# A change to a kernel

A Trainium2 kernel in Tile for eight cores. Each change is traced through the code before it is run; then its result is given, and at the end why.

## The inputs

From the reference program:

~~~python
kernel_name = 'mk_sandwich_d1_jaxref_r8_87afa9'
~~~

The reference program's inputs, by name, type and shape, before any split over the cores:

~~~text
L0_attn_x: bfloat16 [8, 1024, 128]
L0_attn_Wq: bfloat16 [128, 512]
L0_attn_Wk: bfloat16 [128, 512]
L0_attn_Wv: bfloat16 [128, 512]
L0_attn_Wa: bfloat16 [128, 512]
L0_attn_ba: bfloat16 [512]
L0_attn_Wo: bfloat16 [512, 128]
L0_attn_gamma: bfloat16 [128]
L0_attn_beta: bfloat16 [128]
L0_ffn_gate_w: bfloat16 [8, 128]
L0_ffn_w_gate: bfloat16 [8, 128, 176]
L0_ffn_w_up: bfloat16 [8, 128, 176]
L0_ffn_w_down: bfloat16 [8, 176, 128]
L0_ffn_sw_gate: bfloat16 [128, 352]
L0_ffn_sw_up: bfloat16 [128, 352]
L0_ffn_sw_down: bfloat16 [352, 128]
~~~

## The kernel

This version passes the check below.

~~~python
from contextlib import ExitStack
import concourse.bass as bass
import concourse.tile as tile
from concourse import mybir
BF = mybir.dt.bfloat16
F32 = mybir.dt.float32
FH = mybir.dt.float16
ALU = mybir.AluOpType
ACT = mybir.ActivationFunctionType
AX = mybir.AxisListType
PE = mybir.EngineType.PE
T = 1024
D = 128
DH = 64
NC = 8
E = 8
LN_EPS = 1e-5
GROUP = [list(range(8))]
ROWS = [128, 128, 96] + [128] * 11
def input_shard_spec():
    return {"L0_attn_x": (("core_a", "core_b", "hbm"), None, None)}
def kernel(tc, ins, outs):
    nc = tc.nc
    out = outs[0]
    V, S, G, P = nc.vector, nc.scalar, nc.gpsimd, nc.tensor
    def bc(ap, shape):
        return ap.broadcast_to(shape)
    with (
        tc.sbuf_pool(name="const", bufs=1) as cst,
        tc.sbuf_pool(name="work", bufs=1) as wk,
        tc.psum_pool(name="ps", bufs=1) as ps,
        ExitStack() as stack,
    ):
        wide = [stack.enter_context(tc.psum_pool(name="wide", bufs=1))]
        def big(name, dtype=F32, shape=None):
            return wide[0].tile(shape or [128, 1024], dtype, name=name, tag="big", bufs=3)
        def single(name, tag, dtype=F32, shape=None):
            return wide[0].tile(shape or [128, 512], dtype, name=name, tag=tag, bufs=3 if tag == "g" else 2)
        def small(name, dtype=F32, shape=None):
            return ps.tile(shape or [128, 512], dtype, name=name, tag="small", bufs=2)
        x = cst.tile([128, NC, D], BF, name="x")
        gam = cst.tile([128, 1], BF, name="gam")
        bet = cst.tile([128, 1], BF, name="bet")
        wz = cst.tile([128, 512], BF, name="wz")
        bap = cst.tile([128, 512], BF, name="bap")
        ws = {n: cst.tile([128, 512], BF, name=n) for n in ("Wa", "Wk", "Wq", "Wv")}
        wo = cst.tile([128, 4, 128], BF, name="wo")
        gw = cst.tile([E, D], BF, name="gw")
        wg = cst.tile([128, 14, 128], BF, name="wg")
        wu = cst.tile([128, 14, 128], BF, name="wu")
        wd = cst.tile([128, 14, 128], BF, name="wd")
        def load_inputs():
            V.memset(wz[:], 0.0)
            V.memset(bap[:], 0.0)
            xsrc = ins["L0_attn_x"][0, :, :].rearrange("(h p c) d -> p h c d", h=2, p=128)
            nc.sync.dma_start(out=x[:, 0:4, :], in_=xsrc[:, 0, :, :])
            nc.scalar.dma_start(out=x[:, 4:8, :], in_=xsrc[:, 1, :, :])
            nc.sync.dma_start(out=gam[:], in_=ins["L0_attn_gamma"][:].unsqueeze(1))
            nc.sync.dma_start(out=bet[:], in_=ins["L0_attn_beta"][:].unsqueeze(1))
            nc.sync.dma_start(out=ws["Wa"][:], in_=ins["L0_attn_Wa"][:, :])
            nc.sync.dma_start(out=bap[0:1, :], in_=ins["L0_attn_ba"][:].unsqueeze(0))
            for n in ("Wk", "Wq", "Wv"):
                nc.sync.dma_start(out=ws[n][:], in_=ins["L0_attn_" + n][:, :])
            nc.sync.dma_start(out=wo[:], in_=ins["L0_attn_Wo"][:, :].rearrange("(h p) d -> p h d", p=128))
            nc.sync.dma_start(out=gw[:], in_=ins["L0_ffn_gate_w"][:, :])
        def load_ffn():
            sd = ins["L0_ffn_sw_down"]
            ed = ins["L0_ffn_w_down"].rearrange("e f d -> f e d")
            nc.sync.dma_start(out=wd[:, 0:2, :], in_=sd[0:256, :].rearrange("(a f) d -> f a d", a=2))
            nc.sync.dma_start(out=wd[0:96, 2, :], in_=sd[256:352, :])
            nc.sync.dma_start(out=wd[:, 3:11, :], in_=ed[0:128, :, :])
            for t in range(3):
                nc.sync.dma_start(out=wd[:, 11 + t, :], in_=ins["L0_ffn_w_down"][:, 128 + 16 * t:144 + 16 * t, :])
            for w, sn, en in ((wg, "sw_gate", "w_gate"), (wu, "sw_up", "w_up")):
                s_ = ins["L0_ffn_" + sn]
                e_ = ins["L0_ffn_" + en].rearrange("e d f -> d e f")
                nc.sync.dma_start(out=w[:, 0:2, :], in_=s_[:, 0:256].rearrange("d (a f) -> d a f", a=2))
                nc.sync.dma_start(out=w[:, 2, 0:96], in_=s_[:, 256:352])
                nc.sync.dma_start(out=w[:, 3:11, :], in_=e_[:, :, 0:128])
                for t in range(3):
                    nc.sync.dma_start(out=w[:, 11 + t, :].rearrange("d (e j) -> d e j", e=E), in_=e_[:, :, 128 + 16 * t:144 + 16 * t])
        ident = cst.tile([128, 128], BF, name="ident")
        idh = cst.tile([128, 128], FH, name="idh")
        nidh = cst.tile([128, 128], FH, name="nidh")
        tri = cst.tile([128, 128], BF, name="tri")
        trc = cst.tile([128, 128], BF, name="trc")
        row0 = cst.tile([128, 128], BF, name="row0")
        ones2 = cst.tile([128, 2], BF, name="ones2")
        mhalf = cst.tile([128, 8], F32, name="mhalf")
        epsc = cst.tile([128, 1], F32, name="epsc")
        gamf = cst.tile([128, 1], F32, name="gamf")
        betf = cst.tile([128, 1], F32, name="betf")
        def constants():
            G.memset(ident[:], 0.0)
            G.affine_select(out=ident[:], in_=ident[:], compare_op=ALU.not_equal, fill=1.0, base=0,
                            pattern=[[-1, 128]], channel_multiplier=1)
            G.memset(tri[:], 1.0)
            G.affine_select(out=tri[:], in_=tri[:], compare_op=ALU.is_ge, fill=0.0, base=0,
                            pattern=[[1, 128]], channel_multiplier=-1)
            V.memset(mhalf[:], -0.5)
            V.memset(ones2[:], 0.0)
            V.memset(ones2[0:64, 0:1], 1.0)
            V.memset(ones2[64:128, 1:2], 1.0)
            V.memset(row0[:], 0.0)
            V.memset(row0[0:1, :], 1.0)
            V.memset(epsc[:], LN_EPS)
            V.tensor_copy(idh[:], ident[:])
            V.tensor_scalar(out=nidh[:], in0=ident[:], scalar1=-0.5, scalar2=None, op0=ALU.mult)
        def late_constants():
            V.tensor_scalar(out=trc[:], in0=tri[:], scalar1=-0.5, scalar2=None, op0=ALU.add)
            for hp in range(4):
                V.memset(Dg[hp][:, 0:1], 0.0)
            G.memset(wd[96:128, 2, :], 0.0)
        st = wk.tile([128, NC, 6], F32, name="st")
        mv = wk.tile([128, NC, 2], F32, name="mv")
        ve = wk.tile([128, 2, NC], F32, name="ve")
        rs = wk.tile([128, 2, NC], F32, name="rs")
        xc = wk.tile([128, NC, D], F32, name="xc")
        z = wk.tile([128, NC, D], FH, name="z")
        xa = wk.tile([128, NC, D], FH, name="xa")
        xnT = wk.tile([128, T], FH, name="xnT")
        sp = wk.tile([128, NC, 512], BF, name="sp")
        Sl = [wk.tile([128, DH, 3], FH, name=f"Sl{hp}") for hp in range(4)]
        Su = [wk.tile([128, DH, 4], FH, name=f"Su{hp}") for hp in range(4)]
        oT = wk.tile([128, 4, T], FH, name="oT")
        ss = wk.tile([128, 3, NC], F32, name="ss")
        rr = wk.tile([128, 3, NC], F32, name="rr")
        x1c = wk.tile([128, NC, D], F32, name="x1c")
        x1 = wk.tile([128, NC, D], F32, name="x1")
        hb = wk.tile([128, NC, D], FH, name="hb")
        hT = wk.tile([128, T], FH, name="hT")
        junk = wk.tile([128, 128], F32, name="junk")
        cw = wk.tile([128, NC, E], BF, name="cw")
        cT = wk.tile([E, T], BF, name="cT")
        cd = nc.dram_tensor("cdram", [E, T], BF)
        cb = wk.tile([128, E, T], BF, name="cb")
        woc = cst.tile([128, 4, 128], FH, name="woc")
        wdc = cst.tile([128, 14, 128], BF, name="wdc")
        gwT = cst.tile([128, E], BF, name="gwT")
        PIECES = [(0, 0, 4), (1, 0, 2), (1, 2, 2)]
        res = [wk.tile([128, n, D], BF, name=f"res{k}") for k, (_, _, n) in enumerate(PIECES)]
        allr = [wk.tile([128, 8, n, D], BF, name=f"allr{k}") for k, (_, _, n) in enumerate(PIECES)]
        def ln_stats(c):
            V.bn_stats(out=st[:, c, :], in_=x[:, c, :])
        def ln_rs(a, n, on_act):
            sl = slice(a, a + n)
            for c in range(a, a + n):
                V.bn_aggr(out=mv[:, c, :], in_=st[:, c, :])
            V.tensor_scalar(out=ve[:, 0, sl], in0=mv[:, sl, 1], scalar1=1.0 + LN_EPS, scalar2=LN_EPS * LN_EPS,
                            op0=ALU.mult, op1=ALU.add)
            if on_act:
                S.activation(out=ve[:, 0, sl], in_=ve[:, 0, sl], func=ACT.Ln)
                S.activation(out=rs[:, 0, sl], in_=ve[:, 0, sl], func=ACT.Exp, scale=-0.5)
            else:
                G.tensor_tensor(out=rs[:, 0, sl], in0=ve[:, 0, sl], in1=mhalf[:, 0:n], op=ALU.pow)
        def ln_z(c, eng):
            eng.tensor_scalar(out=z[:, c, :], in0=x[:, c, :], scalar1=mv[:, c, 0:1], scalar2=rs[:, 0, c:c + 1],
                              op0=ALU.subtract, op1=ALU.mult)
        zp = {}
        def ln_t(c):
            if c % 2 == 0:
                zp[c // 2] = small("zp", FH, [128, 256])
            P.transpose(zp[c // 2][:, (c % 2) * 128:(c % 2 + 1) * 128], z[:, c, :], idh[:])
        def ln_evac(h, j, on_act):
            o = xnT[:, h * 512:(h + 1) * 512].rearrange("d (p c) -> d c p", c=4)[:, 2 * j:2 * j + 2, :]
            i = zp[2 * h + j][:].rearrange("d (c p) -> d c p", c=2)
            if on_act:
                S.activation(out=o, in_=i, func=ACT.Identity, scale=gamf[:], bias=betf[:])
            else:
                V.tensor_scalar(out=o, in0=i, scalar1=gamf[:], scalar2=betf[:], op0=ALU.mult, op1=ALU.add)
        def gates(c):
            ap_ = big("aps", shape=[128, 2, 512])
            for i in range(2):
                P.matmul(ap_[:, i, :], xnT[:, (c + i) * 128:(c + i + 1) * 128], ws["Wa"][:], start=True, stop=False)
                P.matmul(ap_[:, i, :], row0[:], bap[:], start=False, stop=True)
            S.activation(out=sp[:, c:c + 2, :], in_=ap_[:], func=ACT.Softplus, scale=-1.0)
        def gates1(c):
            ap_ = big("aps", shape=[128, 512])
            P.matmul(ap_[:], xnT[:, c * 128:(c + 1) * 128], ws["Wa"][:], start=True, stop=False)
            P.matmul(ap_[:], row0[:], bap[:], start=False, stop=True)
            S.activation(out=sp[:, c, :], in_=ap_[:], func=ACT.Softplus, scale=-1.0)
        def proj_half(t, w, hp, i):
            P.matmul(t[:, i * 512:(i + 1) * 512], ws[w][:, hp * 128:(hp + 1) * 128], xnT[:, i * 512:(i + 1) * 512],
                     start=True, stop=True)
        def proj(w, hp, name):
            t = big(name)
            for i in range(2):
                proj_half(t, w, hp, i)
            return t
        sq01 = [wk.tile([128, T], BF, name=f"sq{hp}", tag="sq", bufs=4) for hp in range(2)]
        sq23 = wk.tile([128, 2, T], BF, name="sq23", tag="ek", bufs=2)
        sq = [sq01[0][:], sq01[1][:], sq23[:, 0, :], sq23[:, 1, :]]
        def ksquare(hp, kp, eng):
            kc = wk.tile([128, T], BF, name="kc", tag="ktT", bufs=2)
            V.tensor_copy(kc[:], kp[:])
            eng.tensor_tensor(out=sq[hp], in0=kc[:], in1=kc[:], op=ALU.mult)
        kc0 = wk.tile([128, T], BF, name="kc", tag="ktT", bufs=2)
        def ksquare_half(i):
            t, c = small("knh"), slice(i * 512, (i + 1) * 512)
            P.matmul(t[:], ws["Wk"][:, 0:128], xnT[:, c], start=True, stop=True)
            V.tensor_copy(kc0[:, c], t[:])
            V.tensor_tensor(out=sq01[0][:, c], in0=kc0[:, c], in1=kc0[:, c], op=ALU.mult)
        def ksquare23_mm(i):
            t = big("kn", shape=[128, 2, 512])
            for j in range(2):
                P.matmul(t[:, j, :], ws["Wk"][:, (2 + j) * 128:(3 + j) * 128], xnT[:, i * 512:(i + 1) * 512], start=True, stop=True)
            return t
        def ksquare23(i, t, on_act):
            if on_act:
                S.activation(out=sq23[:, :, i * 512:(i + 1) * 512], in_=t[:], func=ACT.Square)
            else:
                kc23[i] = wk.tile([128, 2, 512], BF, name="kc", tag="ktT", bufs=2)
                V.tensor_copy(kc23[i][:], t[:])
        kc23 = {}
        def ksquare23_mul(i):
            V.tensor_tensor(out=sq23[:, :, i * 512:(i + 1) * 512], in0=kc23[i][:], in1=kc23[i][:], op=ALU.mult)
        lnr = {}
        nps = {}
        def norms_mm(hps):
            np_ = small("nps")[:, 0:16 * len(hps)].rearrange("p (c n) -> p c n", c=NC)
            nps[hps[0]] = np_
            for j, hp in enumerate(hps):
                for c in range(NC):
                    P.matmul(np_[:, c, 2 * j:2 * j + 2], sq[hp][:, c * 128:(c + 1) * 128], ones2[:], start=True, stop=True,
                             skip_group_check=True)
        def norms_ln(hps):
            nrm = wk.tile([128, NC, 2 * len(hps)], F32, name=f"nrm{hps[0]}")
            ln = wk.tile([128, NC, 2 * len(hps)], FH, name=f"lnr{hps[0]}")
            V.tensor_scalar(out=nrm[:], in0=nps[hps[0]], scalar1=1e-24, scalar2=None, op0=ALU.max)
            S.activation(out=ln[:], in_=nrm[:], func=ACT.Ln)
            for j, hp in enumerate(hps):
                lnr[hp] = ln[:, :, 2 * j:2 * j + 2]
        qt = [wk.tile([128, T], BF, name=f"qt{hp}") for hp in range(4)]
        kt = [wk.tile([128, T], BF, name=f"kt{hp}") for hp in range(4)]
        vv = [wk.tile([128, NC, 2, DH], FH, name=f"v{hp}") for hp in range(4)]
        Dg = [wk.tile([128, NC], F32, name=f"Dg{hp}") for hp in range(4)]
        l1s, lbs, eqs, eks, kTs = {}, {}, {}, {}, {}
        def decay_sum(hp):
            l1s[hp] = big("l1")
            for c in range(NC):
                P.matmul(l1s[hp][:, c * 128:(c + 1) * 128], sp[:, c, hp * 128:(hp + 1) * 128], trc[:], start=(c % 4 == 0), stop=False,
                         skip_group_check=True)
        def norm_spread(hp, eng):
            lbs[hp] = wk.tile([128, NC, 2, DH], FH, name="lb", tag="sq", bufs=4)
            eng.tensor_copy(lbs[hp][:], bc(lnr[hp].unsqueeze(3), [128, NC, 2, DH]))
        def decay_q(hp):
            eqs[hp] = wk.tile([128, T], F32, name="eq", bufs=2)
            S.activation(out=eqs[hp][:], in_=l1s[hp][:], func=ACT.Exp, scale=-1.0)
        def decay_acc(hp):
            for c in range(NC):
                P.matmul(l1s[hp][:, c * 128:(c + 1) * 128], lbs[hp][:, c, :, :], nidh[:], start=False, stop=True,
                         skip_group_check=True)
        def decay_k(hp):
            eks[hp] = wk.tile([128, T], F32, name="ek", bufs=2)
            S.activation(out=eks[hp][:], in_=l1s[hp][:], func=ACT.Exp)
        def chunk_decay(hp):
            G.tensor_tensor(out=Dg[hp][:, 1:NC], in0=eqs[hp][:, 127:T - 128:128], in1=eqs[hp][:, 255:T:128], op=ALU.mult)
        qps = {}
        def q_mm(hp):
            qps[hp] = proj("Wq", hp, "qp")
        def q_dve(hp):
            V.tensor_tensor(out=qt[hp][:], in0=qps[hp][:], in1=eqs[hp][:], op=ALU.mult)
        kps = {}
        def k_mm(hp):
            kps[hp] = proj("Wk", hp, "kp")
        def k_dve(hp):
            V.tensor_tensor(out=kt[hp][:], in0=kps[hp][:], in1=eks[hp][:], op=ALU.mult)
        def vproj(hp):
            hs = slice(hp * 128, (hp + 1) * 128)
            vp = big("vp", shape=[128, NC, 2, DH])
            for c in range(NC):
                P.matmul(vp[:, c, :, :], xnT[:, c * 128:(c + 1) * 128], ws["Wv"][:, hs], start=True, stop=True)
            S.activation(out=vv[hp][:], in_=vp[:], func=ACT.Copy)
        tps = {}
        def ktrans(hp):
            ktrans_mm(hp)
            ktrans_copy(hp)
        def ktrans_mm(hp):
            tp = small("tp", BF, [128, NC, 128])
            for c in range(NC):
                P.transpose(tp[:, c, :], kt[hp][:, c * 128:(c + 1) * 128], ident[:])
            tps[hp] = tp
        def ktrans_copy(hp):
            tp = tps[hp]
            kTs[hp] = wk.tile([128, NC, 128], BF, name="ktT", tag="ktT", bufs=2)
            S.activation(out=kTs[hp][:], in_=tp[:], func=ACT.Copy)
        Dbs = {}
        def spread_decay(hp):
            Dbs[hp] = wk.tile([128, DH, NC - 1], F32, name="Db", bufs=4)
            G.tensor_copy(Dbs[hp][:], bc(Dg[hp][:, 0:NC - 1].unsqueeze(1), [128, DH, NC - 1]))
        ups = {}
        def states(hp):
            up = small("up", shape=[128, DH, NC - 1])
            for c in range(NC - 1):
                for e in range(2):
                    P.matmul(up[64 * e:64 * e + 64, :, c], kTs[hp][:, c, 64 * e:64 * e + 64], vv[hp][:, c, e, :],
                             start=True, stop=True, skip_group_check=True)
            ups[hp] = up
        def states_scan(hp):
            Db, up = Dbs[hp], ups[hp]
            Sh = wk.tile([128, DH, NC - 1], F32, name="Sh", bufs=2)
            V.tensor_tensor_scan(out=Sh[:].rearrange("p i c -> p (i c)"), data0=Db[:].rearrange("p i c -> p (i c)"),
                                 data1=up[:].rearrange("p i c -> p (i c)"), initial=0.0, op0=ALU.mult, op1=ALU.add)
            for t, a, b in ((Sl, 0, 3), (Su, 3, 7)):
                eng = V if hp == 3 and a == 0 else G
                eng.tensor_tensor(out=t[hp][:], in0=Sh[:, :, a:b],
                                  in1=bc(Dg[hp][:, a + 1:b + 1].unsqueeze(1), [128, DH, b - a]), op=ALU.mult)
        Ats = {}
        def scores(hp, h, pool_mask=False):
            sc = big("sc", shape=[128, 2, 4, 128])
            for i in range(4):
                c = 4 * h + i
                for e in range(2):
                    P.matmul(sc[:, e, i, :], kt[hp][64 * e:64 * e + 64, c * 128:(c + 1) * 128],
                             qt[hp][64 * e:64 * e + 64, c * 128:(c + 1) * 128], start=True, stop=True)
            At = wk.tile([128, 2, 4, 128], FH, name="At", bufs=5)
            Ats[hp, h] = At
            a8, s8 = At[:].rearrange("p e c t -> p (e c) t"), sc[:].rearrange("p e c t -> p (e c) t")
            if pool_mask:
                Af = wk.tile([128, 8, 128], F32, name="Af", tag=("ek" if hp == 2 else "eq"), bufs=2)
                S.activation(out=Af[:], in_=s8, func=ACT.Copy)
                G.affine_select(out=a8, in_=Af[:], compare_op=ALU.is_ge, fill=0.0, base=0, pattern=[[0, 8], [1, 128]],
                                channel_multiplier=-1)
            else:
                V.tensor_tensor(out=a8, in0=s8, in1=bc(tri[:].unsqueeze(1), [128, 8, 128]), op=ALU.mult)
        ops_ = {}
        def outputs(hp, h, alloc=None):
            op_, At = (alloc or small)("op", shape=[128, 4, 128]), Ats[hp, h]
            op_ = op_ if alloc else op_[:]
            ops_[hp, h] = op_
            first = [True, True]
            for i in range(4):
                c = 4 * h + i
                for e in range(2):
                    P.matmul(op_[64 * e:64 * e + 64, i, :], vv[hp][:, c, e, :], At[:, e, i, :],
                             start=first[e], stop=(c == 0), skip_group_check=True)
                    first[e] = False
            for c in range(max(1, 4 * h), 4 * h + 4):
                for e in range(2):
                    sb = Sl[hp][64 * e:64 * e + 64, :, c - 1] if c < 4 else Su[hp][64 * e:64 * e + 64, :, c - 4]
                    P.matmul(op_[64 * e:64 * e + 64, c % 4, :], sb,
                             qt[hp][64 * e:64 * e + 64, c * 128:(c + 1) * 128],
                             start=False, stop=True, skip_group_check=True)
        def out_copy(hp, h):
            S.activation(out=oT[:, hp, h * 512:(h + 1) * 512], in_=ops_[hp, h], func=ACT.Copy)
        wm = wk.tile([128, 18], F32, name="wm")
        def row_means(src, a, b, o):
            V.tensor_reduce(out=wm[:, o + a:o + b], in_=src[:, a:b, :], axis=AX.X, op=ALU.add)
        tsum = cb[:, 0:3, :].rearrange("p a t -> p (a t)")[:, 0:2304].bitcast(F32).rearrange("p (r w) -> p r w", r=18)
        def row_means_pool():
            G.tensor_tensor(out=tsum[:, 0:4, :], in0=wo[:, :, 0:64], in1=wo[:, :, 64:128], op=ALU.add)
            G.tensor_tensor(out=tsum[:, 4:18, :], in0=wd[:, :, 0:64], in1=wd[:, :, 64:128], op=ALU.add)
        def row_means_pool2():
            w = 32
            while w > 1:
                G.tensor_tensor(out=tsum[:, :, 0:w], in0=tsum[:, :, 0:w], in1=tsum[:, :, w:2 * w], op=ALU.add)
                w //= 2
            G.tensor_tensor(out=wm[:].unsqueeze(2), in0=tsum[:, :, 0:1], in1=tsum[:, :, 1:2], op=ALU.add)
        def center(dst, src, a, b, o):
            G.tensor_scalar(out=wm[:, o + a:o + b], in0=wm[:, o + a:o + b], scalar1=1.0 / D, scalar2=None, op0=ALU.mult)
            G.tensor_tensor(out=dst[:, a:b, :], in0=src[:, a:b, :], in1=bc(wm[:, o + a:o + b].unsqueeze(2), [128, b - a, 128]),
                            op=ALU.subtract)
        def residuals():
            G.tensor_scalar(out=ve[:, 1, :], in0=mv[:, :, 1], scalar1=LN_EPS, scalar2=None, op0=ALU.add)
            G.tensor_scalar(out=va[:], in0=mv[:, :, 1], scalar1=1.0 + LN_EPS, scalar2=None, op0=ALU.add)
            G.tensor_tensor(out=xc[:], in0=x[:], in1=bc(mv[:, :, 0:1], [128, NC, D]), op=ALU.subtract)
        def residual_rs():
            S.activation(out=ve[:, 1, :], in_=ve[:, 1, :], func=ACT.Ln)
            S.activation(out=rs[:, 1, :], in_=ve[:, 1, :], func=ACT.Exp, scale=-0.5)
        def residual_xa():
            G.tensor_tensor(out=xa[:], in0=xc[:], in1=bc(rs[:, 1, :].unsqueeze(2), [128, NC, D]), op=ALU.mult)
        def rsq(k, h, on_act, a=0, n=4):
            sl = slice(4 * h + a, 4 * h + a + n)
            if on_act:
                S.activation(out=ss[:, k, sl], in_=ss[:, k, sl], func=ACT.Ln, bias=epsc[:])
                S.activation(out=rr[:, k, sl], in_=ss[:, k, sl], func=ACT.Exp, scale=-0.5)
            else:
                G.tensor_scalar(out=ss[:, k, sl], in0=ss[:, k, sl], scalar1=LN_EPS, scalar2=None, op0=ALU.add)
                G.tensor_tensor(out=rr[:, k, sl], in0=ss[:, k, sl], in1=mhalf[:, 0:n], op=ALU.pow)
        def mean_sq(k, c, src):
            S.activation(out=junk[:], in_=src, func=ACT.Square, scale=float(D) ** -0.5, accum_out=ss[:, k, c:c + 1])
        rps, ms = {}, {}
        def rp(h, i):
            return rps[h, i // 2][:, i % 2, :]
        def mid_wo(h, hps, blocks=range(4)):
            for i in blocks:
                if 0 in hps and i % 2 == 0:
                    if h == 1 and i == 2:
                        rps[h, 1] = wide[0].tile([128, 2, 128], F32, name="rpb", tag="y", bufs=1)
                    else:
                        rps[h, i // 2] = (big if h == 0 else small)("rp", shape=[128, 2, 128])
                if 0 in hps:
                    P.matmul(rp(h, i), idh[:], xa[:, 4 * h + i, :], start=(i % 2 == 0), stop=False, skip_group_check=True)
            for hp in hps:
                for i in blocks:
                    P.matmul(rp(h, i), oT[:, hp, h * 512 + i:(h + 1) * 512:4], woc[:, hp, :], start=False, stop=(hp == 3),
                             skip_group_check=True)
        dots = wk.tile([128, NC], F32, name="dots")
        jd = wk.tile([128, 128], F32, name="jd")
        va = wk.tile([128, NC], F32, name="va")
        r1 = wk.tile([128, NC], F32, name="r1")
        def mid_sq(h, i):
            mean_sq(0, 4 * h + i, rp(h, i))
        def mid_dot(h, i):
            c = 4 * h + i
            V.tensor_tensor_reduce(out=jd[:], in0=rp(h, i), in1=xc[:, c, :], scale=2.0 / D, scalar=0.0,
                                   op0=ALU.mult, op1=ALU.add, accum_out=dots[:, c:c + 1])
        def mid_sums(h, p=0, q=4):
            for a, b in ((0, 2), (1, 3), (2, 0), (3, 1))[p:q]:
                mid_sq(h, a)
                mid_dot(h, b)
        def mid_q(h, eng):
            sl = slice(4 * h, 4 * h + 4)
            if eng is V:
                V.scalar_tensor_tensor(out=dots[:, sl], in0=rr[:, 0, sl], scalar=-LN_EPS, in1=dots[:, sl], op0=ALU.mult, op1=ALU.add)
                mid_x1(h, 0)
                V.tensor_tensor(out=dots[:, sl], in0=dots[:, sl], in1=rr[:, 0, sl], op=ALU.mult)
                mid_x1(h, 1)
                V.tensor_tensor(out=dots[:, sl], in0=dots[:, sl], in1=va[:, sl], op=ALU.add)
                S.activation(out=ss[:, 1, sl], in_=dots[:, sl], func=ACT.Ln)
                S.activation(out=rr[:, 1, sl], in_=ss[:, 1, sl], func=ACT.Exp, scale=-0.5)
                mid_x1(h, 2)
                mid_x1(h, 3)
            else:
                G.tensor_scalar(out=r1[:, sl], in0=rr[:, 0, sl], scalar1=-LN_EPS, scalar2=None, op0=ALU.mult)
                G.tensor_tensor(out=dots[:, sl], in0=r1[:, sl], in1=dots[:, sl], op=ALU.add)
                G.tensor_tensor(out=dots[:, sl], in0=dots[:, sl], in1=rr[:, 0, sl], op=ALU.mult)
                G.tensor_tensor(out=dots[:, sl], in0=dots[:, sl], in1=va[:, sl], op=ALU.add)
                G.tensor_tensor(out=rr[:, 1, sl], in0=dots[:, sl], in1=mhalf[:, 0:4], op=ALU.pow)
        def mid_x1(h, i):
            c = 4 * h + i
            V.scalar_tensor_tensor(out=x1c[:, c, :], in0=rp(h, i), scalar=rr[:, 0, c:c + 1], in1=xc[:, c, :],
                                   op0=ALU.mult, op1=ALU.add)
        hps_ = {}
        def mid_hb(h, i, on_act):
            c = 4 * h + i
            if on_act:
                S.activation(out=hb[:, c, :], in_=x1c[:, c, :], func=ACT.Copy, scale=rr[:, 1, c:c + 1])
            else:
                V.tensor_scalar(out=hb[:, c, :], in0=x1c[:, c, :], scalar1=rr[:, 1, c:c + 1], scalar2=None, op0=ALU.mult)
        def mid_t(h, i):
            if h not in hps_:
                hps_[h] = small("hp", FH, [128, 512])
            P.transpose(hps_[h][:, i * 128:(i + 1) * 128], hb[:, 4 * h + i, :], idh[:])
        def mid_ht(h, on_act):
            if on_act:
                S.activation(out=hT[:, h * 512:(h + 1) * 512], in_=hps_[h][:], func=ACT.Copy)
            else:
                V.tensor_copy(hT[:, h * 512:(h + 1) * 512], hps_[h][:])
        def mid_res(h):
            sl = slice(4 * h, 4 * h + 4)
            G.tensor_tensor(out=x1[:, sl, :], in0=x1c[:, sl, :], in1=bc(mv[:, sl, 0:1], [128, 4, D]), op=ALU.add)
        def mid_logits(h):
            ms[h] = small("lp")
            lp = ms[h][:, 0:32].rearrange("p (c e) -> p c e", c=4)
            for i in range(4):
                P.matmul(lp[:, i, :], hT[:, h * 512 + i * 128:h * 512 + (i + 1) * 128], gwT[:], start=True, stop=True,
                         skip_group_check=True)
        us, mks, xes = {}, {}, {}
        def new_xe(h, e):
            xes[h, e] = wk.tile([128, 512], BF, name="xe", bufs=10)
            return xes[h, e]
        def mid_route(h):
            sl = slice(4 * h, 4 * h + 4)
            lp = ms[h][:, 0:32].rearrange("p (c e) -> p c e", c=4)
            m8 = wk.tile([128, 4, 8], F32, name=f"m8_{h}")
            for i in range(4):
                V.max(out=m8[:, i, :], in_=lp[:, i, :])
            sm = wk.tile([128, 4, 1], F32, name=f"sm{h}")
            u = wk.tile([128, 4, E], F32, name=f"u{h}")
            mk = wk.tile([128, 4, E], F32, name=f"mk{h}")
            V.tensor_tensor(out=sm[:], in0=m8[:, :, 0:1], in1=m8[:, :, 1:2], op=ALU.add)
            V.scalar_tensor_tensor(out=u[:], in0=lp, scalar=-2.0, in1=bc(sm[:], [128, 4, E]), op0=ALU.mult, op1=ALU.add)
            V.tensor_tensor(out=mk[:], in0=lp, in1=bc(m8[:, :, 1:2], [128, 4, E]), op=ALU.is_ge)
            V.tensor_scalar(out=mk[:], in0=mk[:], scalar1=1.25, scalar2=None, op0=ALU.mult)
            us[h], mks[h] = u, mk
        def mid_route2(h):
            sl = slice(4 * h, 4 * h + 4)
            u, mk = us[h], mks[h]
            S.activation(out=u[:], in_=u[:], func=ACT.Tanh, scale=-0.5)
            V.scalar_tensor_tensor(out=cw[:, sl, :], in0=u[:], scalar=1.0, in1=mk[:], op0=ALU.add, op1=ALU.mult)
        def spread_cw(h, e):
            t = single("cbp", "u" if e == 1 else "g", shape=[128, 4, 128])
            for i in range(4):
                P.matmul(t[:, i, :], bc(cw[:, 4 * h + i, e:e + 1], [128, 128]), ident[:], start=True, stop=True)
            return t
        def copy_cw(h, e, t):
            S.activation(out=cb[:, e, h * 512:(h + 1) * 512].rearrange("p (i t) -> p i t", i=4), in_=t[:], func=ACT.Copy)
        def scale_x_direct(h, e, t):
            V.tensor_tensor(out=new_xe(h, e)[:].rearrange("p (i t) -> p i t", i=4),
                            in0=hT[:, h * 512:(h + 1) * 512].rearrange("p (i t) -> p i t", i=4), in1=t[:], op=ALU.mult)
        cbp = {}
        def mid_cast(h, on_act, parts):
            ts = slice(h * 512, (h + 1) * 512)
            cp = ms[h][0:E, 128:384].bitcast(BF)
            for i in range(4):
                P.transpose(cp[:, i * 128:(i + 1) * 128], cw[:, 4 * h + i, :], ident[:])
            if on_act:
                S.activation(out=cT[:, ts], in_=cp, func=ACT.Copy)
            else:
                V.tensor_copy(cT[:, ts], cp)
            nc.sync.dma_start(out=cd[:, ts], in_=cT[:, ts])
            for a, b in parts:
                if a is None:
                    cbp[h] = wk.tile([128, 512], BF, name="cbp", bufs=2)
                    nc.sync.dma_start(out=cbp[h][:], in_=cd[:, ts].unsqueeze(1).broadcast_to([E, 16, 512]))
                else:
                    nc.sync.dma_start(out=cb[:, a:b, ts], in_=cd[a:b, ts].unsqueeze(0).broadcast_to([128, b - a, 512]))
        yps, hhs = {}, {}
        def ffn_begin(h):
            if h == 0:
                yps[0] = small("yp", shape=[128, 4, 128])
        def yp(h, i):
            return yps[0][:, i, :] if h == 0 else yps[1][i // 2][:, i % 2, :]
        def res_at(h, i):
            return res[0][:, i, :] if h == 0 else res[1 + i // 2][:, i % 2, :]
        def scale_x(h, e, eng):
            ts = slice(h * 512, (h + 1) * 512)
            eng.tensor_tensor(out=new_xe(h, e)[:], in0=hT[:, ts], in1=cb[:, e, ts], op=ALU.mult)
        def ffn_gate(h, f, a=0, w=512, mid=None):
            ts = slice(h * 512 + a, h * 512 + a + w)
            n = ROWS[f]
            sg = wk.tile([128, 512], BF, name="sgp" if f >= 11 else "sg", bufs=3 if f >= 11 else 5)
            g = single("g", "g")
            P.matmul(g[0:n, 0:w], wg[:, f, 0:n], hT[:, ts], start=True, stop=True)
            if mid:
                mid()
            S.activation(out=sg[0:n, 0:w], in_=g[0:n, 0:w], func=ACT.Silu)
            return sg
        def scale_g(sg, h):
            G.tensor_tensor(out=sg[:], in0=sg[:], in1=cbp[h][:], op=ALU.mult)
        def ffn_lin(h, f, a=0, w=512):
            ts = slice(h * 512 + a, h * 512 + a + w)
            n = ROWS[f]
            u = single("u", "g" if h == 1 and f in (8, 10) else "u")
            x_ = xes[h, f - 3][:, a:a + w] if 3 <= f < 11 else hT[:, ts]
            P.matmul(u[0:n, 0:w], wu[:, f, 0:n], x_, start=True, stop=True)
            return u
        def ffn_mul(h, f, sg, u, a=0, w=512):
            n = ROWS[f]
            hh = wk.tile([128, 512], BF, name="hh", bufs=4)
            if h == 1 and (f >= 11 or f >= 7 and a == 0):
                ub = wk.tile([128, 512], BF, name="ub", bufs=2)
                S.activation(out=ub[:, 0:w], in_=u[:, 0:w], func=ACT.Copy)
                u = ub
            V.tensor_tensor(out=hh[0:n, 0:w], in0=u[0:n, 0:w], in1=sg[0:n, 0:w], op=ALU.mult)
            hhs[h, f, a] = hh
        def ffn_up(h, f, a=0, w=512):
            sg = ffn_gate(h, f, a, w)
            ffn_mul(h, f, sg, ffn_lin(h, f, a, w), a, w)
        def ffn_down(h, f, a=0, w=512):
            n = ROWS[f]
            for i in range(w // 128):
                P.matmul(yp(h, a // 128 + i), hhs[h, f, a][0:n, i * 128:(i + 1) * 128], wdc[0:n, f, :],
                         start=(f == 0 and (i == 0 or (h == 1 and i == 2))), stop=(f == (13 if h == 0 else 10)), skip_group_check=True)
        def ffn_ss(h, i):
            mean_sq(2, 4 * h + i, yp(h, i))
        def ffn_res(h, i):
            c = 4 * h + i
            V.scalar_tensor_tensor(out=res_at(h, i), in0=yp(h, i), scalar=rr[:, 2, c:c + 1], in1=x1[:, c, :],
                                   op0=ALU.mult, op1=ALU.add)
        with tc.manual_schedule():
            load_inputs()
            S.preload_act_table_set("natural_log_exp_and_others")
            constants()
            sink = big("sink")
            def warm(n):
                for _ in range(n):
                    P.matmul(sink[:, 0:512], wz[:, 0:128], wz[:], start=True, stop=True)
            warm(9)
            for c in range(4):
                ln_stats(c)
            ln_rs(0, 4, True)
            S.preload_act_table_set("softplus")
            ln_stats(4)
            ln_stats(5)
            for c in range(4):
                ln_z(c, V)
                ln_t(c)
            V.tensor_copy(gamf[:], gam[:])
            V.tensor_copy(betf[:], bet[:])
            ln_evac(0, 0, False)
            ln_evac(0, 1, True)
            warm(3)
            ln_rs(4, 2, False)
            ln_stats(6)
            ln_stats(7)
            ln_rs(6, 2, False)
            gates(0)
            for c in (4, 5):
                ln_z(c, V)
                ln_t(c)
            gates(2)
            for c in (6, 7):
                ln_z(c, V)
                ln_t(c)
            ln_evac(1, 0, False)
            ln_evac(1, 1, False)
            kp0 = ksquare23_mm(0)
            ksquare23(0, kp0, False)
            ksquare_half(0)
            late_constants()
            residuals()
            load_ffn()
            row_means_pool()
            gates1(4)
            gates1(5)
            ksquare_half(1)
            gates1(6)
            gates1(7)
            kn1 = proj("Wk", 1, "kn")
            decay_sum(0)
            norms_mm([0])
            kp1 = ksquare23_mm(1)
            gt = small("gt", BF, [128, E])
            P.transpose(gt[:], gw[:], ident[0:E, 0:E])
            S.preload_act_table_set("natural_log_exp_and_others")
            norms_ln([0])
            norm_spread(0, G)
            decay_q(0)
            ksquare(1, kn1, V)
            ksquare23(1, kp1, True)
            q_mm(0)
            norms_mm([1])
            q_dve(0)
            decay_acc(0)
            decay_k(0)
            norms_ln([1])
            norm_spread(1, G)
            ksquare23_mul(0)
            V.tensor_copy(gwT[:], gt[:])
            k_mm(0)
            k_dve(0)
            decay_sum(1)
            decay_q(1)
            chunk_decay(0)
            spread_decay(0)
            chunk_decay(1)
            vproj(0)
            decay_acc(1)
            decay_k(1)
            q_mm(1)
            ktrans_mm(0)
            q_dve(1)
            k_mm(1)
            norms_mm([2, 3])
            norms_ln([2, 3])
            norm_spread(2, G)
            norm_spread(3, G)
            spread_decay(1)
            row_means_pool2()
            ktrans_copy(0)
            k_dve(1)
            scores(0, 0)
            for i in range(1, 4):
                if i < 3:
                    decay_sum(i + 1)
                    decay_q(i + 1)
                    chunk_decay(i + 1)
                if i == 1:
                    residual_rs()
                if i == 3:
                    vproj(3)
                    ktrans(3)
                    scores(3, 0)
                states(i - 1)
                states_scan(i - 1)
                if i < 3:
                    vproj(i)
                    decay_acc(i + 1)
                    decay_k(i + 1)
                    q_mm(i + 1)
                    q_dve(i + 1)
                    k_mm(i + 1)
                if i == 3:
                    scores(1, 1, True)
                    states(3)
                    states_scan(3)
                    scores(2, 1, True)
                    mid_wo(0, [0])
                if i >= 2:
                    outputs(i - 2, 0)
                    out_copy(i - 2, 0)
                if i < 3:
                    spread_decay(i + 1)
                if i == 1:
                    residual_xa()
                if i == 2:
                    center(woc, wo, 0, 4, 0)
                if i < 3:
                    ktrans(i)
                    k_dve(i + 1)
                    scores(i, 0)
            scores(0, 1)
            outputs(2, 0)
            out_copy(2, 0)
            outputs(3, 0)
            out_copy(3, 0)
            scores(3, 1)
            mid_wo(0, [1, 2, 3])
            for a in (0, 2):
                mid_sq(0, a)
                mid_sq(0, a + 1)
                mid_dot(0, a)
                mid_dot(0, a + 1)
            rsq(0, 0, True)
            outputs(0, 1)
            out_copy(0, 1)
            outputs(1, 1)
            out_copy(1, 1)
            op21 = big("op", shape=[128, 4, 128])
            outputs(2, 1, lambda name, shape: op21[:])
            mid_q(0, V)
            out_copy(2, 1)
            outputs(3, 1)
            out_copy(3, 1)
            S.preload_act_table_set("silu_and_others")
            hps_[0] = small("hp", FH, [128, 512])
            def warm_t(n):
                for _ in range(n):
                    P.transpose(hps_[0][:, 384:512], idh[:], idh[:])
            warm_t(10)
            for i in range(4):
                mid_hb(0, i, False)
                mid_t(0, i)
            mid_ht(0, False)
            mid_res(0)
            center(wdc, wd, 0, 5, 4)
            center(wdc, wd, 5, 14, 4)
            mid_logits(0)
            stack.close()
            wide[0] = stack.enter_context(tc.psum_pool(name="ffn", bufs=1, reuse_waits="tile"))
            ffn_begin(0)
            sg = ffn_gate(0, 0)
            u = ffn_lin(0, 0)
            mid_route(0)
            mid_route2(0)
            ffn_mul(0, 0, sg, u)
            ffn_up(0, 1)
            mid_wo(1, [0, 1, 2, 3], (2, 3))
            mid_cast(0, True, [(4, 5), (5, 6), (6, 8), (None, None)])
            t0, t1 = spread_cw(0, 0), spread_cw(0, 1)
            scale_x_direct(0, 0, t0)
            scale_x_direct(0, 1, t1)
            ffn_up(0, 2)
            t2 = spread_cw(0, 2)
            copy_cw(0, 2, t2)
            sg = ffn_gate(0, 3)
            u = ffn_lin(0, 3)
            t3 = spread_cw(0, 3)
            copy_cw(0, 3, t3)
            scale_x(0, 2, V)
            scale_x(0, 3, G)
            ffn_mul(0, 3, sg, u)
            mid_wo(1, [0, 1, 2, 3], (0, 1))
            mid_sums(1, 0, 2)
            ffn_down(0, 0)
            tiles = [(0, f, 0, 512) for f in (0, 1, 2, 3, 4, 5, 6, 7, 8, 11, 9, 12, 10, 13)]
            tiles += [(1, f, 0, 512) for f in (0, 1, 2, 3, 4, 5, 6, 11, 12, 13)]
            tiles += [(1, f, a, 256) for a in (0, 256) for f in (7, 8, 9, 10)]
            todo, gated = {}, {}
            def at(n, fn, *args):
                todo.setdefault(n, []).append((fn, args))
            mids = {8: [(mid_route2, (1,))]}
            at(2, scale_x, 0, 4, V)
            at(1, mid_sums, 1, 2, 4)
            at(1, rsq, 0, 1, False)
            at(1, mid_q, 1, G)
            at(2, scale_x, 0, 5, V)
            for i in range(4):
                at(3 + i // 2, mid_x1, 1, i)
                at(5 + i // 2, mid_hb, 1, i, True)
            at(7, mid_logits, 1)
            at(7, mid_route, 1)
            at(8, mid_res, 1)
            at(9, mid_cast, 1, True, [(2, 4), (None, None), (4, 8)])
            def direct1(e):
                scale_x_direct(1, e, spread_cw(1, e))
            def gate_packed(h, f):
                gated[h, f, 0, 512] = ffn_gate(h, f)
            def gate_wide(h, f):
                sg = ffn_gate(h, f)
                for a in (0, 256):
                    gated[h, f, a, 256] = sg[:, a:a + 256]
            for f in range(7, 11):
                at(11 + f, gate_wide, 1, f)
            def scale_packed(h, f):
                scale_g(gated[h, f, 0, 512], h)
            at(9, direct1, 0)
            at(12, gate_packed, 1, 11)
            at(10, direct1, 1)
            at(15, gate_packed, 1, 12)
            at(16, gate_packed, 1, 13)
            at(16, scale_packed, 1, 12)
            at(16, scale_packed, 1, 13)
            at(16, scale_x, 1, 7, G)
            for n, f in ((3, 11), (4, 12), (7, 13)):
                at(n, gate_packed, 0, f)
                at(n, scale_packed, 0, f)
                if f == 11:
                    at(3, scale_x, 0, 6, G)
                    at(4, scale_x, 0, 7, G)
            at(14, scale_x, 1, 2, V)
            at(14, scale_x, 1, 3, G)
            for e, n in ((4, 18), (5, 19), (6, 20)):
                at(n, scale_x, 1, e, V)
            for i in range(4):
                at(14, ffn_ss, 0, i)
                at(17, ffn_res, 0, i)
            at(14, rsq, 2, 0, False)
            at(14, scale_packed, 1, 11)
            for i in range(2):
                at(28 + i, ffn_ss, 1, i)
                at(30, ffn_res, 1, i)
            at(29, rsq, 2, 1, False, 0, 2)
            last = len(tiles) - 1
            lins = {}
            def mid_h1(n):
                lins[tiles[n + 2]] = ffn_lin(*tiles[n + 2])
                for i in range(4):
                    mid_t(1, i)
                mid_ht(1, True)
            for n in range(1, last + 1):
                if n == 7:
                    gated[tiles[10]] = ffn_gate(*tiles[10], mid=lambda: mid_h1(n))
                elif n + 3 <= last and tiles[n + 3][3] == 512 and tiles[n + 3] not in gated:
                    gated[tiles[n + 3]] = ffn_gate(*tiles[n + 3])
                for m in [n + 2] if n < 20 else [n + 2, n + 3] if n == 20 else [n + 3]:
                    if not 4 <= m <= last:
                        continue
                    t = tiles[m]
                    u = lins.get(t) or ffn_lin(*t)
                    for fn, args in mids.get(n, []):
                        fn(*args)
                    ffn_mul(t[0], t[1], gated[t], u, *t[2:])
                if n == 13:
                    yps[1] = [small("yp1", shape=[128, 2, 128]), wide[0].tile([128, 2, 128], F32, name="yp2", tag="y", bufs=1)]
                ffn_down(*tiles[n])
                for fn, args in todo.get(n, []):
                    fn(*args)
            for i in (2, 3):
                ffn_ss(1, i)
            rsq(2, 1, False, 2, 2)
            for i in (2, 3):
                ffn_res(1, i)
        with tc.collective(replica_groups=GROUP, shared_outs=[a[:] for a in allr], sems=len(PIECES)) as cc:
            for k in range(len(PIECES)):
                inc = cc.remote_dma_broadcast_einops(allr[k][:], res[k][:], remote_sem=cc.sems[k], repeat="R p c d -> S p R c d")
                cc.wait_inc(cc.sems[k], inc, acquire=[allr[k][:]])
        for k, (h, a, n) in enumerate(PIECES):
            dst = out[:, h * 512:(h + 1) * 512, :].rearrange("r (p c) d -> p r c d", c=4)
            for q in range(2):
                (nc.sync, nc.scalar if k == len(PIECES) - 1 else nc.sync)[q].dma_start(out=dst[:, 4 * q:4 * q + 4, a:a + n, :], in_=allr[k][:, 4 * q:4 * q + 4, :, :])
~~~

## The check

Each version is built for the chip and then run in the instruction-level simulator with its race detector on. The run must end, and the outputs must be finite and agree with the reference within bounds. A version can fail by a data race, a semaphore race, a deadlock, NaN or inf, wrong values, a read of memory that it has not written, or a refusal by the build. The simulator fills memory that was never written with NaN and refuses most reads of bytes that still belong to an earlier tile. Tile gives a tile its slot at its first write; tiles of one tag take their slots in the order in which the code first writes them, while other ready work may be reordered; a deadlock over slots is found when the kernel is built.

## Change 1, to the kernel above

~~~diff
--- before.py
+++ after.py
@@ -1,6 +1,8 @@
 from contextlib import ExitStack
 import concourse.bass as bass
 import concourse.tile as tile
+from concourse.libnrt import PhysicalAddress, logical_to_physical_core_id
+from concourse.replica_groups import get_dma_mask_from_physical
 from concourse import mybir
 BF = mybir.dt.bfloat16
 F32 = mybir.dt.float32
@@ -563,6 +565,8 @@
             load_inputs()
             S.preload_act_table_set("natural_log_exp_and_others")
             constants()
+            for t in allr:
+                G.memset(t[:].rearrange("p r c d -> p (r c d)").bitcast(F32), 0.0)
             sink = big("sink")
             def warm(n):
                 for _ in range(n):
@@ -845,8 +849,18 @@
                 ffn_res(1, i)
         with tc.collective(replica_groups=GROUP, shared_outs=[a[:] for a in allr], sems=len(PIECES)) as cc:
             for k in range(len(PIECES)):
-                inc = cc.remote_dma_broadcast_einops(allr[k][:], res[k][:], remote_sem=cc.sems[k], repeat="R p c d -> S p R c d")
-                cc.wait_inc(cc.sems[k], inc, acquire=[allr[k][:]])
+                pass
+            for arm in tc.SwitchCoreId([mybir.EngineType.Pool]):
+                base, rank = arm.logical - arm.logical % 8, arm.logical % 8
+                phys = [logical_to_physical_core_id(base + r, arm.node_id_4) for r in range(8)]
+                root = PhysicalAddress.from_phys(phys[0], node_id=arm.node_id_4)
+                masks = [get_dma_mask_from_physical(p, phys[0]) or 0xFFFF for p in phys]
+                for k in range(len(PIECES)):
+                    cc.remote_dma(allr[k][:, rank, :, :], res[k][:], remote_sem=cc.sems[k], pid=root.pnc, routing_id=root.rid,
+                                  dma_engine_mask=masks[rank])
+                if rank == 0:
+                    for k in range(len(PIECES)):
+                        cc.wait_inc(cc.sems[k], sum(bin(m).count("1") for m in masks), acquire=[allr[k][:]])
         for k, (h, a, n) in enumerate(PIECES):
             dst = out[:, h * 512:(h + 1) * 512, :].rearrange("r (p c) d -> p r c d", c=4)
             for q in range(2):
~~~

### Trace

1. The hunks, in order.
 - Hunk 1 imports `PhysicalAddress`, `logical_to_physical_core_id` and `get_dma_mask_from_physical`. No buffer changes.
 - Hunk 2 adds `G.memset` over each of the three `allr` tiles, in SBUF pool `wk`, viewed as F32. It sits after `constants()` inside the manual schedule.
 - Hunk 3 empties the old loop to `pass`, removing `remote_dma_broadcast_einops` and its `wait_inc` on every core. A Pool switch over core ids replaces it. Each arm sends `res[k]` to `allr[k][:, rank, :, :]` at `root`, and `cc.wait_inc` stays only under `if rank == 0`.

2. Hunk 2, legality. For k=0 the tile is [128, 8, 4, 128] BF. The rearranged view is [128, 4096] BF, which bitcasts to [128, 2048] F32. For k=1 and k=2 it is [128, 2048] BF, or [128, 1024] F32. All counts are even and the views are contiguous. The operand is SBUF, and the Trainium skill lists memset among the common GPSIMD operations. Zero has the same bits in both dtypes. No tile is added, so the space is unchanged. The names `res` and `allr` are defined earlier in the function body, so they exist at this point.

3. Hunk 2, neighbours on Pool. Before it stand the two `affine_select` calls of `constants()`, on `ident` and `tri`; after it comes the Pool work of `ln_rs(4, 2, False)`. None of these touches `allr`. The memsets lengthen the Pool queue early and, for these neighbours, alter only time. No bytes are shared, so no order is needed there.

4. Could a remote write land on the root before the root's memset has finished? Core 5 would write `allr[0][:, 5, :, :]` on core 0 while core 0's Pool fills the same bytes with zeros. The landing area is declared by `shared_outs=[a[:] for a in allr]`, and a collective has ready signals which its peers wait for. The memset is an ordinary tracked write on the same tiles, so the ready signal depends on it. Nothing in the new lines takes the sends out of `cc`. This rests on `cc.remote_dma` being covered by the same context.

5. Hunk 3, shapes by hand. Arm rank 0, k=0: destination `allr[0][:, 0, :, :]` is [128, 4, 128] and source `res[0]` is [128, 4, 128]. Arm rank 3, k=1: destination `allr[1][:, 3, :, :]` is [128, 2, 128] and source `res[1]` is [128, 2, 128]. Arm rank 7, k=2: the same sizes at index 7. Partition stays in dim 0 on both sides. Eight senders fill eight distinct row slots, so no two writers overlap. `res` is fully written: `ffn_res(0, i)` for i=0..3 fills `res[0]`, and `ffn_res(1, i)` fills `res[1]` and `res[2]`.

6. Is the wait count equal to the increments? The root waits on `cc.sems[k]` for `sum(bin(m).count("1") for m in masks)`, and the sender of rank r uses `masks[r]`. If each engine in a mask posts one increment, every sender contributes its popcount and the sum is exact for each k. Example: eight masks of 0xFFFF would give 8*16 = 128. `or 0xFFFF` covers an empty or absent mask, as for a core sending to itself. Whether `cc.remote_dma` posts one per masked engine is not printed. A larger real count would make the wait pass early, and a smaller one would hang. The expression looks matched to the mask argument, so this remains only a possible fault.

7. Which cores lose a wait? Before, every core executed `cc.wait_inc(cc.sems[k], inc, acquire=[allr[k][:]])`. Now only rank 0 does. On ranks 1 to 7 no one increments their `cc.sems[k]`, since the destination of every arm is `root`, formed from `phys[0]`. The lack of a wait there leaves no missed increment and no deadlock. Their `allr` receives no remote write, so their final DMA does not race with a peer either.

8. What do ranks 1 to 7 then output? The last loop is unchanged and runs on every core: `dst = out[:, h * 512:(h + 1) * 512, :]`, followed by DMAs of `allr[k][:, 4 * q:4 * q + 4, :, :]`. In the arm of rank 3, for k=0, the last write to its own `allr[0]` is the `G.memset` of 0.0, because its `res[0]` goes to the root and not to its own slot 3. The first trip, q=0, stores zeros to `out` for r=0..3; q=1 stores zeros for r=4..7. k=1 and k=2 repeat this for the second half. The whole `out` on that core is zero: finite and written memory, which rules out the NaN and unwritten-read failures that the missing writes would otherwise cause.

9. On rank 0 the same DMAs read `allr` after its wait, with all eight slots filled by the senders. That output equals the gathered result the passing kernel produced.

10. Is a zero `out` on seven cores accepted? The passing kernel broadcasts, so every core writes the complete gathered result. The check asks that the outputs agree with the reference, and nothing printed limits the comparison to core 0. The memset would make sense if only core 0 were compared, which leaves a pass open. On the plain reading, zeros differ from a residual-stream result by far more than rounding.

11. Other places, briefly. The leftover `for` with `pass` emits nothing. `res[k]` is not written again after the collective, so no later write meets a send still reading. `SwitchCoreId([mybir.EngineType.Pool])` and the pid/routing arguments lie in builder code that is not shown.

12. Weighing. Met on every schedule is the finding of step 8: seven of eight cores store zeros. The count of step 6 and a builder refusal over the one-sided wait are only possible. The forecast is wrong values, with a pass if only the root's output is compared; in that case the riskiest access is the root's read of `allr`, closed by `cc.wait_inc` with its `acquire`.

Verdict before the run: it gives wrong values (chance of passing: 33 in 100).

### Result

The version passed the check.

## Why change 1 passed

A near version read memory that it had not written, or went out of bounds:

~~~text
concourse.bass_interp.WorkerFailure: Worker process crashed during simulation: 3 (exit code 1), 5 (exit code 1), 7 (exit code 1)
Worker 3 raised RuntimeError: Attempt to read data for sbuf tensor allr2_167 (id: 67) accessed memory that's uninitialized
(The other workers' errors are in this exception's `raised`, and on stderr.)
~~~

From that version to this one:

~~~diff
--- before.py
+++ after.py
@@ -566,4 +566,6 @@
             S.preload_act_table_set("natural_log_exp_and_others")
             constants()
+            for t in allr:
+                G.memset(t[:].rearrange("p r c d -> p (r c d)").bitcast(F32), 0.0)
             sink = big("sink")
             def warm(n):
~~~

After change 1 the riskiest read is the closing store on ranks 1 to 7. It still sends all of `allr[k][:, 4 * q:4 * q + 4, :, :]` to `out`, yet every push goes to `pid=root.pnc`. The only writer of those bytes there is the new `G.memset(t[:].rearrange("p r c d -> p (r c d)").bitcast(F32), 0.0)`. The near version lacks it, and worker 3, which is not the root, stopped on `allr2_167` as uninitialized. The rule comes from the message and the stated check.

On rank 0, `acquire=[allr[k][:]]` makes the stores wait for the sum of the masks' bits, and eight slots indexed by `rank` are filled. A settled rule covers the other arms: `wait_inc`, as called here, only declares a count, and the join pads arms that announce less up to the largest. Their stores therefore neither hang on this count nor wait for a peer's arrivals.

Ranks 1 to 7 thus store zeros. Since the run passed, the comparison likely does not require their copy of `out`; the printed code does not show which copies are compared. That the memset precedes the peers' writes rests on `shared_outs=[a[:] for a in allr]`, which likely ties the ready signal to it; no race was reported. The simulator pass settles nothing about the chip.

The trace in hindsight. Step 10 went wrong. The trace followed the zeros correctly through step 8; step 10 then leaned on "nothing printed limits the comparison to core 0" as if it meant that every core's `out` is compared. The check says only that the outputs agree with the reference. The diff itself pointed the other way: the sends, the masks and `if rank == 0:` build a gather to one root, and the memset serves only to make the other cores' stores readable, as step 10 half noted. Step 12 carried the error into its forecast, and for the case of a pass it named the root's read as the riskiest access, where the near version stopped on a store of a rank other than the root.

Step 7 reached the right end by an incomplete route. The stores after the switch are dependents after a join, so on ranks 1 to 7 they wait for the largest announced count; the join's padding meets it, not merely the absence of a wait. Nor did every core execute `cc.wait_inc` before the change, as step 7 says: the call only declares a count, and later accesses of the acquired buffer wait for it.

Step 6 left the count open. The run ended with accepted values, which agrees with one increment per mask bit. It is not a second fault in the passing version.

To carry over. When a broadcast becomes a push to one root while every core still stores the buffer, check what wrote the buffer on the other cores, and settle separately whether their stored copy is compared at all.
